# A change to a kernel

A Trainium2 kernel in raw Bass. Each change is traced through the code before it is run; then its result is given, and at the end why.

## The inputs

The reference program's inputs, by name, type and shape:

~~~text
x: float32 [8, 128, 256]
ctx_2048: float32 [8, 128, 256]
L0_xattn_wq: float32 [256, 2048]
L0_xattn_wk: float32 [256, 512]
L0_xattn_wv: float32 [256, 512]
L0_xattn_wo: float32 [2048, 256]
L0_xattn_wk_ctx: float32 [256, 512]
L0_xattn_wv_ctx: float32 [256, 512]
L0_xattn_q_norm_w: float32 [128]
L0_xattn_k_norm_w: float32 [128]
L0_ffn_gate: float32 [8, 256]
L0_ffn_expert_bias: float32 [8]
L0_ffn_w1: float32 [8, 128, 256]
L0_ffn_w2: float32 [8, 256, 128]
L0_ffn_w3: float32 [8, 128, 256]
L0_ffn_shared_w1: float32 [128, 256]
L0_ffn_shared_w2: float32 [256, 128]
L0_ffn_shared_w3: float32 [128, 256]
~~~

## The kernel

This version passes the check below. Parts that the changes do not touch are left out, as marked.

~~~python
from contextlib import ExitStack
import concourse.bass as bass
from concourse import mybir
ALU = mybir.AluOpType
ACT = mybir.ActivationFunctionType
AX_X = mybir.AxisListType.X
F32 = mybir.dt.float32
BF16 = mybir.dt.bfloat16
FP16 = mybir.dt.float16
P = 128
ROPE_THETA = 10000.0
LN_EPS = 1e-5
# ... lines 13 to 24 left out
def seen(eng, sem, count):
    if isinstance(count, int) and count <= 0:
        return
    eng.wait_ge(sem, count)
# ... lines 29 to 32 left out
def xattn_moe_kernel(nc, x, ctx, wq, wk, wv, wo, wk_ctx, wv_ctx, q_norm_w, k_norm_w,
                     gate, expert_bias, w1, w2, w3, sh_w1, sh_w2, sh_w3, cos, sin_signed, out):
    B, L, D = x.shape
# ... lines 36 to 46 left out
    with ExitStack() as stack:
# ... lines 48 to 51 left out
        x_all = sb("x_all", [P, B, D])
        xn2_all = sb("xn2_all", [P, B, D])
# ... lines 54 to 91 left out
        ln_mv = sb("ln_mv", [P, 2])
        ln_ve = sb("ln_ve", [P, 1])
        ln_r1 = sb("ln_r1", [P, 1])
        ln_rs = sb("ln_rs", [P, 1])
        ln2_st = sb("ln2_st", [P, 6])
        ln2_mv = sb("ln2_mv", [P, 2])
        ln2_ve = sb("ln2_ve", [P, 1])
        ln2_rs = sb("ln2_rs", [P, 1])
        xs = sb("xs", [P, D])
# ... lines 101 to 127 left out
        k_t1 = sb("k_t1", [P, G * P])
        k_t2 = sb("k_t2", [P, G * P])
        k_sum = sb("k_sum", [P, G * P])
# ... lines 131 to 175 left out
        xb_homes = (spare[:, 3072:3584], spare[:, 3584:4096], k_sum[:], k_rot[:])
        xbT_homes = (spare[:, 2048:2560], spare[:, 2560:3072], k_t1[:], k_t2[:], kc_n[:], q_t1[:])
# ... lines 178 to 223 left out
        ln_rstd = sem("ln_rstd")
        ln_xs = sem("ln_xs")
        ln_hi = sem("ln_hi")
        ln_lo = sem("ln_lo")
# ... lines 228 to 245 left out
        k_t12 = sem("k_t12")
        k_added = sem("k_added")
        k_norm = sem("k_norm")
# ... lines 249 to 281 left out
        l2_stat = sem("l2_stat")
        l2_aggr = sem("l2_aggr")
        l2_var = sem("l2_var")
        l2_rstd = sem("l2_rstd")
        l2_done = sem("l2_done")
# ... lines 287 to 322 left out
        def tile_of(k, t):
            n, e = k // E, k % E
            return (xb[k % NB][:, :, t, :], xn2_all[:, n * TT + t, :].rearrange("p (c d) -> p c d", c=DC),
# ... lines 326 to 332 left out
        def _(sp):
            xt = x.rearrange("b l d -> l b d")
            sp.dma_start(x_all[:, 0:1, :], xt[:, 0:1, :]).then_inc(d_x0, 16)
# ... lines 336 to 349 left out
            sp.dma_start(x_all[:, 1:B, :], xt[:, 1:B, :]).then_inc(d_x, 16)
# ... lines 351 to 384 left out
            with sp.Fori(6, B) as b:
                next_ctx(b)
            for k in range(E * NT):
                for scaled in (e_scaled, e_scaled2, e_scaled3):
                    sp.wait_ge(scaled, k + 1)
                seen(sp, e_up, k - NX + 1)
                sp.dma_start_transpose(xbT[k % NX].rearrange("p c (t n) -> p (c t) n", t=TT),
                                       xb[k % NB].rearrange("p c t d -> p (c t d)")).then_inc(d_xbT[k % NX], 16)
            with sp.Fori(0, B // 2) as i:
                sp.wait_ge(y_added, i + 1)
                sp.dma_start(out.rearrange("b l d -> l b d")[:, bass.ds(i * 2, 2), :],
                             x_all[:, bass.ds(i * 2, 2), :]).then_inc(d_out, 16)
            sp.wait_ge(d_out, 16 * (B // 2))
        @block.scalar
        def _(act):
# ... lines 400 to 405 left out
            def ln_high(nb):
                act.wait_ge(ln_xs, nb + 1)
                seen(act, in_turned, nb)
                copy(x_hi[:], xs[:]).then_inc(ln_hi, 1)
# ... lines 410 to 429 left out
            def kc_squares(nb):
                seen(act, kc_mean, nb)
                squares(turn, kc_ss, kc_junk, kc_proj, nb + 1, float(P) ** -0.5, kc_sq)
            def k_squares(nb):
                seen(act, k_mean, nb)
                squares(proj[1], k_ss, k_junk, k_t12, nb + 1, float(P) ** -0.5, k_sq)
            def q_squares(b, g):
                u = G * b + g
                seen(act, q_mean, u - 1)
# ... lines 439 to 442 left out
            def kc_scale(nb):
                act.wait_ge(kc_root, nb + 1)
                seen(act, kc_turned, nb)
# ... lines 446 to 455 left out
            def vc_copy(b):
                act.wait_ge(vc_proj, b + 1)
                seen(act, pv_done, G * b)
                copy(v_hi[:, 0, :], proj[1][:], V_SCALE / CW).then_inc(vc_high, 1)
            def v_copy(b):
                act.wait_ge(v_proj, b + 1)
                seen(act, pv_done, G * b)
                copy(v_hi[:, 1, :], turn[:], V_SCALE / XW).then_inc(v_high, 1)
            def exps(b, g, between=()):
                u = G * b + g
                act.wait_ge(s_bias, u + 1)
                seen(act, p_turned, u)
# ... lines 468 to 518 left out
            def row(b, first, last):
                for g in range(G):
# ... lines 521 to 523 left out
                    if g == 1 and first:
                        ln_high(b + 1)
                    if g or not first:
                        p_copy(u - 1)
                    exps(b, g, (kc_copy, k_copy) if g == 3 and not last else ())
                    if g == 1 and not first and not last:
# ... lines 530 to 534 left out
                    if first and g == 3:
# ... lines 536 to 540 left out
                    if (g or not first) and not (g == 3 and last):
# ... lines 542 to 552 left out
                    if first and g == 1:
                        wo_split(0)
                        wo_split(1)
                    if first and g == 2:
                        wo_split(2)
            row(0, True, False)
            with act.Fori(1, B - 1) as b:
                row(b, False, False)
            row(B - 1, False, True)
            def turned(dst, bank, made, signal, blocks="p e c n -> p (e c n)"):
                act.wait_ge(made, 1)
                copy(dst.rearrange(blocks), bank).then_inc(signal, 1)
            def gate_exp(n):
                act.wait_ge(g_logit, n + 1)
                nc.scalar.activation(flat(r_exp[:, n * TT:(n + 1) * TT, :]), gate_ps[n], ACT.Exp,
                                     scale=-1.0).then_inc(g_exp, 1)
            def e_scale(k):
                act.wait_ge(g_weight, k // E + 1)
                if k >= NB:
                    token_turned(act, k - NB)
                dst, src, w = tile_of(k, 0)
                copy(dst, src, w).then_inc(e_scaled3, 1)
            def e_act(k):
                act.wait_ge(e_up, k + 1)
                if k >= 2:
                    act.wait_ge(e_hid, k - 1)
                nc.scalar.activation(silu_e[:, k % 2, :], up_banks(k)[0], ACT.Silu).then_inc(e_silu, 1)
            o_copy(G * B - 2, G - 2)
            gate_exp(0)
            turned(sh13T[:], turn[:], t_sh13, r_sh13, "p a c n -> p (a c n)")
            xn_copy(2)
            p_copy(G * B - 1)
            o_copy(G * B - 1, G - 1)
            for k in range(LEAD):
                e_scale(k)
            for n in range(NT):
                act.wait_ge(sh_up, n + 1)
                seen(act, sh_hid, n)
                nc.scalar.activation(silu_s, shared_banks(n)[0], ACT.Silu).then_inc(sh_silu, 1)
                if n == 0:
                    xn_copy(3)
                e_act(E * n)
                if n == 0:
                    e_act(1)
                    gate_exp(1)
                for k in range(E * n, E * (n + 1)):
                    if k + 1 < E * (n + 1) and k:
                        e_act(k + 1)
                    if k + LEAD < E * NT:
                        e_scale(k + LEAD)
        @block.gpsimd
        def _(pool):
            nc.gpsimd.memset(ident[:], 0.0)
            nc.gpsimd.memset(ident16[:], 0.0)
            nc.gpsimd.memset(identb[:], 0.0)
            nc.gpsimd.memset(causal[:], 0.0)
            nc.gpsimd.memset(eps_q[:], RMS_EPS * P * (Q_SCALE * K_SCALE) ** 2)
            nc.gpsimd.memset(eps_k[:], RMS_EPS * XW ** 2)
            nc.gpsimd.memset(eps_kc[:], RMS_EPS * CW ** 2)
            nc.gpsimd.memset(eps_ln[:], LN_EPS)
            nc.gpsimd.memset(scale_x[:], X_SCALE)
            nc.gpsimd.memset(scale_w[:], W_SCALE)
            nc.gpsimd.memset(power[:], -0.5).then_inc(c_zero, 1)
            pool.wait_ge(c_zero, 1)
            for m in (ident, ident16, identb):
                nc.gpsimd.affine_select(out=m[:], in_=m[:], compare_op=ALU.not_equal, fill=1.0, base=0,
                                        pattern=[[-1, P]], channel_multiplier=1)
            nc.gpsimd.affine_select(out=causal[:], in_=causal[:], compare_op=ALU.is_ge, fill=MASKED, base=0,
                                    pattern=[[-1, P]], channel_multiplier=1).then_inc(c_ready, 1)
            def rstd(mv, ve, rs, aggr, var, root, count):
                pool.wait_ge(aggr, count)
                nc.gpsimd.tensor_tensor(ve[:], mv[:, 1:2], eps_ln[:], ALU.add).then_inc(var, 1)
                pool.wait_ge(var, count)
                nc.gpsimd.tensor_tensor(rs[:], ve[:], power[:, 0:1], ALU.pow).then_inc(root, 1)
            def inv_rms(ss, me, r, eps, summed, mean, root, count):
                pool.wait_ge(summed, count)
                nc.gpsimd.tensor_tensor(me, ss, eps[:], ALU.add).then_inc(mean, 1)
                pool.wait_ge(mean, count)
                nc.gpsimd.tensor_tensor(r, me, power[:], ALU.pow).then_inc(root, 1)
            def ln_root(nb):
                seen(pool, ln_xs, nb)
# ... lines 634 to 639 stand in the diff
                nc.gpsimd.tensor_tensor(x_lo[:], xs[:], x_hi[:], ALU.subtract).then_inc(ln_lo, 1)
# ... lines 641 to 652 stand in the diff
                seen(pool, k_turned, nb)
                nc.gpsimd.tensor_tensor(k_rot[:].rearrange("p (g d) -> p g d", g=G),
                                        k_sum[:].rearrange("p (g d) -> p g d", g=G),
                                        k_r[:].unsqueeze(2).broadcast_to([P, G, P]), ALU.mult).then_inc(k_norm, 1)
            def q_roots(b, g):
                u = G * b + g
                seen(pool, s_exp, u - 3)
                inv_rms(q_ss[:, g, :], q_me[:, g, :], q_r[:, g, :], eps_q, q_sq, q_mean, q_root, u + 1)
            def q_add(b, g):
                u = G * b + g
                pool.wait_ge(q_t12, u + 1)
                seen(pool, q_turned, u)
                nc.gpsimd.tensor_tensor(q_rot[:], q_t1[:], q_t2[:], ALU.add).then_inc(q_added, 1)
            ln_root(0)
            ln_low(0)
            pool.wait_ge(d_tab, 64)
            HW = P // 2
            for w, c, s in ((kw_sb, k_cos, k_sin), (qw_sb, q_cos, q_sin)):
                nc.gpsimd.tensor_tensor(c[:], cos_sb[:], w[:], ALU.mult)
                nc.gpsimd.tensor_tensor(s[:, 0:HW], sin_sb[:, 0:HW], w[:, HW:P], ALU.mult)
                nc.gpsimd.tensor_tensor(s[:, HW:P], sin_sb[:, HW:P], w[:, 0:HW], ALU.mult).then_inc(c_tab, 1)
            kc_roots(0)
            k_roots(0)
            k_scale(0)
            q_add(0, 0)
            q_roots(0, 0)
            q_add(0, 1)
            q_roots(0, 1)
            nc.gpsimd.memset(lower[:], 1.0).then_inc(c_low0, 1)
            pool.wait_ge(c_low0, 1)
            nc.gpsimd.affine_select(out=lower[:], in_=lower[:], compare_op=ALU.is_gt, fill=0.0, base=0,
                                    pattern=[[1, E], [-1, E]], channel_multiplier=0).then_inc(c_low, 1)
            def row(b, first, last, cast=None):
                for g in range(G):
                    if g == 1 and not last:
                        ln_low(b + 1)
                    if (g in (0, 3) or first) and ahead_of(b, g, 2, last):
# ... lines 690 to 695 stand in the diff
                        if g in (1, 2) and not first:
                            q_add(*ahead_of(b, g, 2, last))
                        if g != 2:
# ... lines 699 to 707 stand in the diff
                    if first and g == 1:
                        pool.wait_ge(d_wo, 16)
                        nc.gpsimd.tensor_tensor(wo32[:, own_wo, :], wo32[:, own_wo, :],
                                                scale_w[:].unsqueeze(2).broadcast_to([P, H // 2, D]),
                                                ALU.mult).then_inc(wo_scaled, 1)
                    if first and g == 3:
                        pool.wait_ge(wo_high, 4)
                        nc.gpsimd.tensor_tensor(wo_lo[:, own_wo, :], wo32[:, own_wo, :], wo_hi[:, own_wo, :],
                                                ALU.subtract).then_inc(wo_low2, 1)
                    if cast:
                        for i in cast_slots[g]:
                            cast(i)
            row(0, True, False)
            cast_slots = ((0,), (1,), (), (2, 3))
            quarter = E // 4
            w2_32 = w1_32[:].rearrange("p e (c h) -> p e c h", c=DC)
            def cast_to(dst, src, loaded, signal):
                def quarter_cast(i):
                    if i == 0:
                        pool.wait_ge(loaded, 16)
                    e = slice(i * quarter, (i + 1) * quarter)
                    nc.gpsimd.tensor_copy(dst[:, e], src[:, e]).then_inc(signal, 1)
                return quarter_cast
# ... lines 731 to 737 stand in the diff
                n, e = k // E, k % E
                pool.wait_ge(g_weight, n + 1)
                if k >= NB:
                    token_turned(pool, k - NB)
                tiles = slice(n * TT + TV, (n + 1) * TT)
                nc.gpsimd.tensor_tensor(xb[k % NB][:, :, TV:TT, :].rearrange("p c t d -> p t c d"),
                                        xn2_all[:, tiles, :].rearrange("p t (c d) -> p t c d", c=DC),
                                        weight[:, tiles, e:e + 1].unsqueeze(3).broadcast_to([P, TT - TV, DC, P]),
                                        ALU.mult).then_inc(e_scaled2, 1)
            for k in range(3):
                e_scale(k)
            l2_root(B - 1)
            for k in range(3, E):
                e_scale(k)
            pool.wait_ge(l2_done, B)
            for k in range(E, E * NT):
                e_scale(k)
        @block.vector
        def _(dve):
            def ln_stats(nb):
                dve.wait_ge(d_x0 if isinstance(nb, int) and nb == 0 else d_x, 16)
                nc.vector.bn_stats(ln_st[:], x_all[:, nb, :]).then_inc(ln_stat, 1)
            def ln_gather(nb):
                nc.vector.bn_aggr(ln_mv[:], ln_st[:]).then_inc(ln_aggr, 1)
            def ln_scale(nb):
                dve.wait_ge(ln_rstd, nb + 1)
                seen(dve, ln_lo, nb)
                nc.vector.tensor_scalar(xs[:], x_all[:, nb, :], ln_mv[:, 0:1], ln_rs[:, 0:1],
                                        ALU.subtract, ALU.mult).then_inc(ln_xs, 1)
            def split_low(src, hi, lo, made):
                dve.wait_ge(w_hi, made)
                nc.vector.scalar_tensor_tensor(out=lo, in0=src, scalar=W_SCALE, in1=hi, op0=ALU.mult,
                                               op1=ALU.subtract).then_inc(w_lo, 1)
            def rotate(bank, t1, t2, c, s, signal):
                v = bank[:].rearrange("p (h d) -> p h d", d=P)
                halves = bank[:].rearrange("p (h s d) -> p h s d", s=2, d=P // 2)
                nc.vector.tensor_tensor(t1[:].rearrange("p (h d) -> p h d", d=P), v,
                                        c[:].unsqueeze(1).broadcast_to([P, 4, P]), ALU.mult)
                nc.vector.tensor_tensor(
                    t2[:].rearrange("p (h s d) -> p h s d", s=2, d=P // 2), halves[:, :, ::-1, :],
                    s[:].rearrange("p (s d) -> p s d", s=2).unsqueeze(1).broadcast_to([P, 4, 2, P // 2]),
                    ALU.mult).then_inc(signal, 1)
            def low(lo, src, scale, hi):
                return nc.vector.scalar_tensor_tensor(out=lo, in0=src, scalar=scale, in1=hi, op0=ALU.mult,
                                                      op1=ALU.subtract)
            def cT_low(nb):
                dve.wait_ge(cT_high, nb)
                low(flat(cT_lo[:]), turn[:, 256:512], C_SCALE, flat(cT_hi[:])).then_inc(cT_ready, 1)
            def wc_split(i):
                src, hi, lo = ((wkc, wkc_hi, wkc_lo), (wvc, wvc_hi[:], wvc_lo[:]))[i]
                dve.wait_ge(wc_high, i + 1)
                low(lo, src[:], W_SCALE, hi).then_inc(wc_low, 1)
            def kc_low(nb):
                dve.wait_ge(kc_high, nb + 1)
                low(kT_lo[:, :, 0, :], turn[:].rearrange("p (g t) -> p g t", g=G), kw_scaled[:],
                    kT_hi[:, :, 0, :]).then_inc(kc_ready, 1)
            def k_low(nb):
                dve.wait_ge(k_high, nb + 1)
                low(kT_lo[:, :, 1, :], proj[0][:].rearrange("p (g t) -> p g t", g=G), K_SCALE,
                    kT_hi[:, :, 1, :]).then_inc(k_ready, 1)
            def q_low(b, g):
                dve.wait_ge(q_high, G * b + g + 1)
                low(qT_lo[:], turn[:], Q_SCALE / XW, qT_hi[:]).then_inc(q_ready, 1)
            def vc_low(b):
                dve.wait_ge(vc_high, b + 1)
                low(v_lo[:, 0, :], proj[1][:], V_SCALE / CW, v_hi[:, 0, :]).then_inc(vc_ready, 1)
            def v_low(b):
                dve.wait_ge(v_high, b + 1)
                low(v_lo[:, 1, :], turn[:], V_SCALE / XW, v_hi[:, 1, :]).then_inc(v_ready, 1)
            def o_low(u, g):
                dve.wait_ge(o_high, u + 1)
                low(oT_lo[:, g, :], o_ps[:], O_SCALE / (P_SCALE * V_SCALE), oT_hi[:, g, :]).then_inc(o_ready, 1)
            def wo_split(i):
                dve.wait_ge(wo_high, i + 1)
                heads = slice(i * quarter_heads, (i + 1) * quarter_heads)
                low(wo_lo[:, heads, :], wo32[:, heads, :], W_SCALE, wo_hi[:, heads, :]).then_inc(wo_low, 1)
            def k_turn(nb):
                dve.wait_ge(k_proj, nb + 1)
                seen(dve, k_added, nb)
                rotate(proj[1], k_t1, k_t2, k_cos, k_sin, k_t12)
            def k_add(nb):
                dve.wait_ge(k_t12, nb + 1)
                seen(dve, k_norm, nb)
                nc.vector.tensor_tensor(k_sum[:], k_t1[:], k_t2[:], ALU.add).then_inc(k_added, 1)
            def q_turn(b, g):
                u = G * b + g
                dve.wait_ge(q_proj, u + 1)
                seen(dve, q_added, u)
                rotate(proj[g % 2], q_t1, q_t2, q_cos, q_sin, q_t12)
# ... lines 827 to 832 stand in the diff
                seen(dve, s_exp, u)
                nc.vector.tensor_tensor(nbias[:], nmax[:], q_r[:, g, :], ALU.mult).then_inc(s_bias, 1)
            def normalise(b, g):
                u = G * b + g
                dve.wait_ge(s_exp, u + 1)
                nc.vector.reciprocal(rden[:], den[:]).then_inc(s_rden, 1)
                dve.wait_ge(s_rden, u + 1)
                for h in range(R):
                    last = nc.vector.tensor_scalar(probs[:, h, :], probs[:, h, :], rden[:, h:h + 1], None, ALU.mult)
                last.then_inc(s_probs, 1)
            def p_low(u):
                for a in range(2):
                    dve.wait_ge(p_high, 2 * u + 1 + a)
                    low(pT_lo[:, a, :], pt_ps[:, a, :], P_SCALE, pT_hi[:, a, :]).then_inc(p_ready, 1)
            def residual(b):
                dve.wait_ge(wo_done, b + 1)
                nc.vector.scalar_tensor_tensor(out=x_all[:, b, :], in0=proj[0][:, 0:D],
                                               scalar=1.0 / (O_SCALE * W_SCALE), in1=x_all[:, b, :], op0=ALU.mult, op1=ALU.add).then_inc(x1_ready, 1)
                dve.wait_ge(d_x, 16)
                dve.wait_ge(x1_ready, b + 1)
                nc.vector.bn_stats(ln2_st[:], x_all[:, b, :]).then_inc(l2_stat, 1)
                dve.wait_ge(d_x, 16)
                dve.wait_ge(l2_stat, b + 1)
# ... lines 856 to 861 stand in the diff
                dve.wait_ge(n_turned[i], 1)
                nc.vector.tensor_copy(xn2T[:, :, i * 2 * P:(i + 1) * 2 * P],
                                      xn2_banks[i].rearrange("p (c t) -> p c t", c=DC)).then_inc(n_ready[i], 1)
            ln_stats(0)
            dve.wait_ge(ln_stat, 1)
            ln_gather(0)
            ln_scale(0)
            split_low(wk32[:], wk_hi[:], wk_lo[:], 1)
            split_low(wq32[:, :, 0:GW], wq_hi[:, :, 0:GW], wq_lo[:, :, 0:GW], 2)
            wc_split(0)
            dve.wait_ge(c_tab, 2)
            k_turn(0)
            k_add(0)
            split_low(wq32[:, :, GW:2 * GW], wq_hi[:, :, GW:2 * GW], wq_lo[:, :, GW:2 * GW], 3)
            q_turn(0, 0)
            dve.wait_ge(c_kw, 1)
            kc_low(0)
            split_low(wq32[:, :, 2 * GW:3 * GW], wq_hi[:, :, 2 * GW:3 * GW], wq_lo[:, :, 2 * GW:3 * GW], 4)
            k_low(0)
            q_low(0, 0)
            q_turn(0, 1)
            split_low(wq32[:, :, 3 * GW:4 * GW], wq_hi[:, :, 3 * GW:4 * GW], wq_lo[:, :, 3 * GW:4 * GW], 5)
            dve.wait_ge(d_x, 16)
# ... lines 885 to 892 stand in the diff
                    if first and g == 0:
# ... lines 894 to 905 stand in the diff
                        ln_stats(b + 1)
                        dve.wait_ge(ln_stat, b + 2)
                    if g == 2 and last:
                        xn_copy(0)
                    if g == 3 and not last:
                        kc_low(b + 1)
                        k_low(b + 1)
                    normalise(b, g)
                    if g == 3 and first:
                        wo_split(1)
                    if g == 2 and not last:
                        k_turn(b + 1)
                    if g == 0 and not last:
                        ln_gather(b + 1)
                    if g == 1 and not first:
                        residual(b - 1)
                    if g == 1 and first:
                        wc_split(1)
                    if g == 1 and not last:
                        cT_low(b + 1)
                    if g == 0:
# ... lines 927 to 934 stand in the diff
            with dve.Fori(1, B - 1) as b:
                row(b, False, False)
            row(B - 1, False, True)
            steps = [0]
            def then_wait(ins):
                steps[0] += 1
                ins.then_inc(g_step, 1)
                dve.wait_ge(g_step, steps[0])
            def router(n, part):
                ts = slice(n * TT, (n + 1) * TT)
                if part == 0:
                    dve.wait_ge(g_exp, n + 1)
                    then_wait(nc.vector.tensor_scalar(r_den[:, ts], r_exp[:, ts], 1.0, None, ALU.add))
                    then_wait(nc.vector.reciprocal(score[:, ts], r_den[:, ts]))
                    then_wait(nc.vector.tensor_tensor(key[:, ts], score[:, ts],
                                                      bias_sb[:].unsqueeze(1).broadcast_to([P, TT, E]), ALU.add))
                if part == 1:
                    rival = key[:, ts].unsqueeze(2).broadcast_to([P, TT, E, E])
                    own = key[:, ts].unsqueeze(3).broadcast_to([P, TT, E, E])
                    nc.vector.tensor_tensor(tied[:, ts], rival, own, ALU.is_equal)
                    then_wait(nc.vector.tensor_tensor(ahead[:, ts], rival, own, ALU.is_gt))
                if part == 2:
                    then_wait(nc.vector.tensor_tensor(tied[:, ts], tied[:, ts],
                                                      lower[:].unsqueeze(1).broadcast_to([P, TT, E, E]), ALU.mult))
                    then_wait(nc.vector.tensor_tensor(ahead[:, ts], ahead[:, ts], tied[:, ts], ALU.add))
                if part == 3:
                    then_wait(nc.vector.tensor_reduce(rank[:, ts], ahead[:, ts], AX_X, ALU.add))
                    nc.vector.scalar_tensor_tensor(out=weight[:, ts], in0=rank[:, ts], scalar=TOP_K - 0.5,
                                                   in1=score[:, ts], op0=ALU.is_lt,
                                                   op1=ALU.mult).then_inc(g_weight, 1)
            def e_scale(k):
                dve.wait_ge(g_weight, k // E + 1)
                if k >= NB:
                    token_turned(dve, k - NB)
                dst, src, w = tile_of(k, 1)
                nc.vector.tensor_scalar(dst, src, w, None, ALU.mult).then_inc(e_scaled, 1)
            def e_hidden(k):
                dve.wait_ge(e_silu, k + 1)
                seen(dve, e_down, k - 1)
                nc.vector.tensor_tensor(hid_e[:, k % 2, :], up_banks(k)[1], silu_e[:, k % 2, :],
                                        ALU.mult).then_inc(e_hid, 1)
            dve.wait_ge(c_low, 1)
            dve.wait_ge(d_sh, 80)
            router(0, 0)
            router(0, 1)
            p_low(G * B - 1)
            router(0, 2)
            router(0, 3)
# ... lines 983 to 988 stand in the diff
            e_scale(3)
            e_scale(4)
            for n in range(NT):
                dve.wait_ge(sh_silu, n + 1)
                nc.vector.tensor_tensor(hid_s, shared_banks(n)[1], silu_s, ALU.mult).then_inc(sh_hid, 1)
                for k in range(E * n, E * (n + 1)):
                    e_hidden(k)
                    if k == 1:
                        router(1, 0)
                    if 1 <= k < 4:
                        router(1, k)
                    if k + LEAD < E * NT:
                        e_scale(k + LEAD)
                dve.wait_ge(e_down, E * (n + 1))
                for i in range(2):
                    rows = slice(n * TT + 2 * i, n * TT + 2 * i + 2)
                    nc.vector.tensor_tensor(x_all[:, rows, :], proj[i][:].rearrange("p (t d) -> p t d", d=D),
                                            x_all[:, rows, :], ALU.add).then_inc(y_added, 1)
        @block.tensor
        def _(pe):
            def project(bank, hi, lo, cols, signal):
                n = 0
                for a, w in ((0, hi), (0, lo), (1, hi)):
                    for c in range(DC):
                        last = nc.tensor.matmul(bank[:], xT[:, a, c, :], w[:, c, cols], start=(n == 0),
                                                stop=(n == 3 * DC - 1))
                        n += 1
                last.then_inc(signal, 1)
            def project_ctx(b, bank, w, hi, lo, signal):
                if isinstance(b, int) and b == 0:
                    terms = ((cT, w),)
                else:
                    terms = ((cT_hi, hi), (cT_hi, lo), (cT_lo, hi))
                for i, (a, w) in enumerate(terms):
                    for c in range(DC):
                        last = nc.tensor.matmul(bank[:], a[:, c, :], w[:, c, :], start=(i == 0 and c == 0),
                                                stop=(i == len(terms) - 1 and c == DC - 1))
                last.then_inc(signal, 1)
            def turn_inputs(nb):
                pe.wait_ge(ln_lo, nb + 1)
                pe.wait_ge(ln_hi, nb + 1)
                pe.wait_ge(d_ctx, 16 * (nb + 1))
                seen(pe, q_ready, G * nb - 1)
                x16 = turn[:, 0:256].bitcast(FP16)
                for a, src in enumerate((x_hi, x_lo)):
                    for c in range(DC):
                        nc.tensor.transpose(x16[:, (a * DC + c) * P:(a * DC + c + 1) * P],
                                            src[:, c * P:(c + 1) * P], ident16[:])
                for c in range(DC):
                    last = nc.tensor.transpose(turn[:, 256 + c * P:256 + (c + 1) * P], ctx_b[:, c * P:(c + 1) * P],
                                               ident[:])
                last.then_inc(in_turned, 1)
            def kc(nb):
                pe.wait_ge(cT_ready, nb + 1)
                seen(pe, q_ready, G * nb)
                if not (isinstance(nb, int) and nb == 0):
                    pe.wait_ge(wc_low, 1)
                project_ctx(nb, turn, wkc, wkc_hi, wkc_lo, kc_proj)
            def kc_turn(nb):
                if isinstance(nb, int) and nb == 0:
                    pe.wait_ge(kc_norm, 1)
                else:
                    pe.wait_ge(q_ready, G * nb + 1)
                for g in range(G):
                    last = nc.tensor.transpose(turn[:, g * P:(g + 1) * P], kc_n[:, g * P:(g + 1) * P], ident[:])
                last.then_inc(kc_turned, 1)
            def k(nb):
                pe.wait_ge(xT_ready, nb + 1)
                seen(pe, q_sq, G * nb)
                project(proj[1], wk_hi, wk_lo, slice(0, G * P), k_proj)
            def k_turn(nb):
                pe.wait_ge(k_norm, nb + 1)
                pe.wait_ge(q_sq, G * nb + 1)
                for g in range(G):
                    last = nc.tensor.transpose(proj[0][:, g * P:(g + 1) * P], k_rot[:, g * P:(g + 1) * P], ident[:])
                last.then_inc(k_turned, 1)
            def q(b, g):
                if g == 0:
                    pe.wait_ge(xT_ready, b + 1)
                    seen(pe, q_sq, G * b - 1)
                    seen(pe, x1_ready, b - 1)
# ... lines 1070 to 1104 left out
            def scores(b, g):
# ... lines 1106 to 1114 left out
                for pair in range(2):
                    seen(pe, (s_exp_half, s_exp)[pair], u)
# ... lines 1117 to 1131 left out
            def turn_probs(b, g):
                u = G * b + g - 1
                pe.wait_ge(s_probs, u + 1)
                seen(pe, p_ready, 2 * u)
# ... lines 1136 to 1140 left out
            def mix(u, g):
                seen(pe, o_ready, u)
# ... lines 1143 to 1187 left out
            def turn_xn2(i, free):
                pe.wait_ge(*free)
                pe.wait_ge(l2_done, 2 * i + 2)
                for c in range(DC):
                    for t in range(2):
                        last = nc.tensor.transpose(xn2_banks[i][:, (2 * c + t) * P:(2 * c + t + 1) * P],
                                                   xn2_all[:, 2 * i + t, c * P:(c + 1) * P], ident[:])
# ... lines 1195 to 1226 left out
            def row(b, first, last):
                for g in range(G):
# ... lines 1229 to 1232 left out
                    if g or not first:
                        turn_probs(b, g)
                    if first and g < 2:
# ... lines 1236 to 1244 left out
                    if g == 0:
                        vc(b)
                        if not first:
# ... lines 1248 to 1251 left out
                    if g == 1:
                        if not first:
# ... lines 1254 to 1269 left out
            with pe.Fori(1, B - 1) as b:
# ... lines 1271 to 1308 left out
            def shared_down(n):
# ... lines 1310 to 1312 left out
                seen(pe, y_added, 2 * n)
# ... lines 1314 to 1362 left out
~~~

## The check

Each version is built for the chip and then run in the instruction-level simulator with its race detector on. The run must end, and the outputs must be finite and agree with the reference within bounds. A version can fail by a data race, a semaphore race, a deadlock, NaN or inf, wrong values, a read of memory that it has not written, or a refusal by the build. The simulator fills memory that was never written with NaN and refuses most reads of bytes that still belong to an earlier tile.

## Change 1, to the kernel above

~~~diff
--- before.py
+++ after.py
@@ -634,6 +634,11 @@
                 rstd(ln_mv, ln_ve, ln_r1, ln_aggr, ln_var, ln_root1, nb + 1)
                 pool.wait_ge(ln_root1, nb + 1)
                 nc.gpsimd.tensor_tensor(ln_rs[:], ln_r1[:], scale_x[:], ALU.mult).then_inc(ln_rstd, 1)
+            def ln_scale(nb):
+                pool.wait_ge(ln_rstd, nb + 1)
+                seen(pool, ln_lo, nb)
+                nc.gpsimd.tensor_scalar(xs[:], x_all[:, nb, :], ln_mv[:, 0:1], ln_rs[:, 0:1],
+                                        ALU.subtract, ALU.mult).then_inc(ln_xs, 1)
             def ln_low(nb):
                 pool.wait_ge(ln_hi, nb + 1)
                 seen(pool, in_turned, nb)
@@ -641,12 +646,20 @@
             def l2_root(b):
                 seen(pool, l2_done, b)
                 rstd(ln2_mv, ln2_ve, ln2_rs, l2_aggr, l2_var, l2_rstd, b + 1)
+            def second_norm(b):
+                pool.wait_ge(l2_rstd, b + 1)
+                nc.gpsimd.tensor_scalar(xn2_all[:, b, :], x_all[:, b, :], ln2_mv[:, 0:1], ln2_rs[:, 0:1],
+                                        ALU.subtract, ALU.mult).then_inc(l2_done, 1)
             def kc_roots(nb):
                 seen(pool, kc_norm, nb)
                 inv_rms(kc_ss[:], kc_me[:], kc_r[:], eps_kc, kc_sq, kc_mean, kc_root, nb + 1)
             def k_roots(nb):
                 seen(pool, k_norm, nb)
                 inv_rms(k_ss[:], k_me[:], k_r[:], eps_k, k_sq, k_mean, k_root, nb + 1)
+            def k_add(nb):
+                pool.wait_ge(k_t12, nb + 1)
+                seen(pool, k_norm, nb)
+                nc.gpsimd.tensor_tensor(k_sum[:], k_t1[:], k_t2[:], ALU.add).then_inc(k_added, 1)
             def k_scale(nb):
                 pool.wait_ge(k_added, nb + 1)
                 pool.wait_ge(k_root, nb + 1)
@@ -690,6 +703,7 @@
                         q_add(*ahead_of(b, g, 2, last))
                     if g == 0 and first:
                         ln_root(b + 1)
+                        ln_scale(b + 1)
                     if g == 2 and not last:
                         kc_roots(b + 1)
                     if ahead_of(b, g, 2, last):
@@ -699,9 +713,12 @@
                             q_roots(*ahead_of(b, g, 2, last))
                     if g == 0 and not first and not last:
                         ln_root(b + 1)
+                        ln_scale(b + 1)
                     if g == 1 and not first:
                         l2_root(b - 1)
+                        second_norm(b - 1)
                     if g == 2 and not last:
+                        k_add(b + 1)
                         k_roots(b + 1)
                         k_scale(b + 1)
                         q_roots(b + 1, 0)
@@ -731,7 +748,7 @@
             row(1, False, False, cast_to(w1_b, w1_32, d_w1, w1_cast))
             row(2, False, False, cast_to(w3_b, w1_32, d_w3, w3_cast))
             row(3, False, False, cast_to(w2_b, w2_32, d_w2, w2_cast))
-            with pool.Fori(4, B - 1) as b:
+            for b in range(4, B - 1):
                 row(b, False, False)
             row(B - 1, False, True)
             def e_scale(k):
@@ -827,6 +844,10 @@
             def scores_max(b, g):
                 u = G * b + g
                 dve.wait_ge(s_done, u + 1)
+                if g == 0:
+                    dve.wait_ge(ln_xs, b + 1)
+                if g == 1:
+                    seen(dve, l2_done, b - 1)
                 nc.vector.tensor_reduce(nmax[:], sc_ps[:], AX_X, ALU.max, negate=True).then_inc(s_max, 1)
                 dve.wait_ge(s_max, u + 1)
                 dve.wait_ge(q_root, u + 1)
@@ -856,6 +877,7 @@
                 nc.vector.bn_aggr(ln2_mv[:], ln2_st[:]).then_inc(l2_aggr, 1)
             def second_norm(b):
                 dve.wait_ge(l2_rstd, b + 1)
+                seen(dve, l2_done, b)
                 nc.vector.tensor_scalar(xn2_all[:, b, :], x_all[:, b, :], ln2_mv[:, 0:1], ln2_rs[:, 0:1],
                                         ALU.subtract, ALU.mult).then_inc(l2_done, 1)
             def xn_copy(i):
@@ -885,8 +907,6 @@
             def row(b, first, last):
                 for g in range(G):
                     u = G * b + g
-                    if g == 1 and first:
-                        ln_scale(b + 1)
                     scores_max(b, g)
                     if g == 3 and first:
                         wo_split(0)
@@ -894,12 +914,8 @@
                         split_low(wv32[:], wv_hi[:], wv_lo[:], G + 2)
                     if ahead_of(b, g, 1, last):
                         q_low(*ahead_of(b, g, 1, last))
-                    if g == 1 and not first and not last:
-                        ln_scale(b + 1)
                     if g or not first:
                         p_low(u - 1)
-                    if g == 2 and not first:
-                        second_norm(b - 1)
                     if ahead_of(b, g, 2, last):
                         q_turn(*ahead_of(b, g, 2, last))
                     if g == 0 and not last:
@@ -927,8 +943,6 @@
                         v_low(b)
                     if g or not first:
                         o_low(u - 1, (g - 1) % G)
-                    if g == 2 and not last:
-                        k_add(b + 1)
                     if g == 0:
                         vc_low(b)
             row(0, True, False)
@@ -983,6 +997,7 @@
             o_low(G * B - 1, G - 1)
             e_scale(0)
             e_scale(1)
+            dve.wait_ge(l2_done, B - 1)
             residual(B - 1)
             e_scale(2)
             second_norm(B - 1)
~~~

### Trace

1. The hunks in order.
   - Pool gains `ln_scale`, which reads `x_all`, `ln_mv` and `ln_rs`, writes `xs` and increments `ln_xs`.
   - Pool gains `second_norm` (`x_all`, `ln2_mv`, `ln2_rs` to `xn2_all`, `l2_done`) and `k_add` (`k_t1`, `k_t2` to `k_sum`, `k_added`).
   - Pool's `row` calls `ln_scale(b + 1)` after `ln_root(b + 1)`, `second_norm(b - 1)` after `l2_root(b - 1)`, and `k_add(b + 1)` before `k_roots(b + 1)`.
   - `pool.Fori(4, B - 1)` becomes a Python `range`.
   - DVE `scores_max` gains waits on `ln_xs` (g 0) and `l2_done` (g 1). DVE `second_norm` gains `seen(dve, l2_done, b)`.
   - DVE's row loses `ln_scale`, `second_norm` and `k_add`. The tail gains `dve.wait_ge(l2_done, B - 1)`.

2. Operand legality. Each new Pool operand is an SBUF tensor: `xs`, `x_all`, `ln_mv`, `ln_rs`, `xn2_all`, `ln2_mv`, `ln2_rs`, `k_sum`, `k_t1`, `k_t2`. The Trainium skill's PSUM page forbids GpSimd any PSUM operand; none appears. `ln_mv[:, 0:1]` and `ln_rs[:, 0:1]` are `[P, 1]` per-partition scalars of one declared form. The opcodes are ordinary elementwise subtract and multiply and, in `k_add`, add. Nothing here points to a build refusal.

3. `ln_scale` inputs, nb = 1. Does Pool see `x_all[:, 1, :]` loaded, though it never waits on `d_x`? DVE does `dve.wait_ge(d_x, 16)` before `bn_stats`, waits `ln_stat` 2, then `bn_aggr` increments `ln_aggr`. `rstd` on Pool does `pool.wait_ge(aggr, count)` with count 2. The chain DMA, DVE, Pool is complete, and it also covers `ln_mv`. `ln_rs` is made on Pool and `pool.wait_ge(ln_rstd, nb + 1)` stands between, which the GPSIMD page requires between dependent Pool instructions if different cores touch the bytes.

4. `xs` reuse. Can Pool overwrite `xs` for nb while ACT still copies `xs` of nb-1? `seen(pool, ln_lo, nb)` needs `ln_low(nb - 1)` complete, and that one did `pool.wait_ge(ln_hi, nb)`, which ACT raises after `copy(x_hi[:], xs[:])`. Both readers are finished. The next `ln_low` reads `xs` only after `ln_hi`, itself after `ln_xs`.

5. `ln_mv` and `x_all` overwrites, the DVE side. Removing `ln_scale` from DVE removes its wait on `ln_rstd`. What now holds `ln_gather(b + 1)` until Pool has read `ln_mv` for b? In row b at g 0, `scores_max` runs first with `dve.wait_ge(ln_xs, b + 1)`, so `ln_scale(b)` is complete, and it followed both `rstd` reads. `ln_gather(b + 1)` comes after in the same g. The same wait covers `residual(b)`, which writes `x_all[:, b, :]` at row b+1, g 1. For b = 0, count 1 comes from DVE's own `ln_scale(0)`; for b = 1, from Pool in row 0 g 0; for b = 7 (taking B = 8), from Pool in row 6 g 0. All are raised before DVE needs them.

6. `ln_xs` has two incrementing engines. DVE adds 1 once; Pool's first increment follows `ln_root(1)`, which begins with `seen(pool, ln_xs, nb)`, 1 here. The increments are therefore ordered, and no wait can be met by either one.

7. `second_norm` on Pool, b-1 = 0 in row 1. `l2_root(0)` waits `l2_aggr` 1. DVE's `residual(0)` writes `x_all[:, 0, :]`, waits `x1_ready`, runs `bn_stats`, waits `l2_stat`, runs `bn_aggr`. Hence `x_all` and `ln2_mv` are ready. `pool.wait_ge(l2_rstd, b + 1)` covers `ln2_rs`, and `l2_root(1)` waits `l2_done` 1 before rewriting it.

8. `ln2_mv` rewrite. `residual(b)` runs in row b+1 g 1 and must follow Pool's `second_norm(b - 1)`, the increment that makes `l2_done` b. `scores_max(b + 1, 1)` waits `seen(dve, l2_done, b)`. Row 1 gives 0, row 2 gives 1, row 7 gives 6; `residual(6)` needs 6. The count is exact. `residual(7)` stands in the tail and needs 7: `dve.wait_ge(l2_done, B - 1)` supplies it.

9. `l2_done` across two engines. Pool raises 1 to 7, DVE raises 8 after a wait for 7, so the order is fixed. Pool's tail `l2_root(7)` and DVE's `second_norm(7)` meet at `l2_rstd` 8. PE's `turn_xn2` waits 2, 4, 6, 8 remain meaningful. Pool waits `l2_done` 8 before the second half of its `e_scale` calls.

10. Readers of `xn2_all` outside PE. `e_scale` on ACT, DVE and Pool waits only `g_weight`. For n = 0 the weights follow `g_exp`, from gate logits whose feeding matmuls lie in omitted lines; the transposes wait `l2_done` 4, and those writes are Pool's in rows 1 to 4. The DVE reads of tile 1 are no longer on the writer's engine, but row 7's `scores_max` at g 1 already waited `l2_done` 6, so tile 1 is certainly complete. For n = 1 the later tail wait of 7 covers tile 5.

11. `y_added` writes on DVE overwrite `x_all` rows that Pool read in `second_norm`. DVE's wait for 7 in the tail precedes them; row 7 was normalised by DVE itself. The line closes it.

12. `k_add` on Pool, nb = 1. `pool.wait_ge(k_t12, 2)` follows DVE's second rotate product. Is `k_t1`, whose instruction has no increment, also complete? The PSUM page gives VectorE's queue as strict FIFO, and the vector page says the next op does not start until the pipe empties, save the unheld case. In the rotate both products write to SBUF from the one PSUM bank, and the second carries the signal. `q_add` on Pool consumes an identical pair by `q_t12`. That parallel proves nothing about silicon, but in-order completion on one queue leaves no printed path for an exposed `k_t1`.

13. `k_t1` and `k_sum` reuse. DVE `k_turn(nb)` waits `seen(dve, k_added, nb)`, now Pool's completion of the reads. Pool's write of `k_sum` waits `k_norm` nb, after `k_scale(nb - 1)` read it; `k_scale` waits `k_added` nb+1. DVE's single `k_added` is passed by Pool's `k_scale(0)` wait before Pool adds the second. In the tail `k_sum` and `k_t1` become expert buffers; `k_norm` leads through the PE transpose and ACT to DVE's `k_low`, so the old accesses are finished.

14. Deadlock at row b, g 2. Pool waits `k_t12` b+2 before `k_roots`. DVE's `k_turn(b + 1)` follows `normalise(b, 2)` and needs `k_proj` and `k_added` b+1 from Pool's previous row. `q_turn` ahead needs `q_added` of earlier units. None of these stands behind Pool's `k_add(b + 1)`. PE's `k` waits `xT_ready` and `q_sq`, whose inputs come from Pool's g 1 and earlier work.

15. Deadlock at g 0 and g 1. Pool's `ln_scale` adds waits on its own earlier `ln_rstd` and `ln_lo`; `ln_root` already blocked at that place for `ln_aggr`. `second_norm` likewise adds only Pool's own `l2_rstd`. DVE's new `l2_done` wait asks for a Pool instruction one row back. No cycle forms.

16. Unrolled loop. `range(4, 7)` gives rows 4, 5, 6, with integer `b` as rows 1 to 3 already had; `cast` is None, so no cast repeats. Every count is the same integer as the loop would produce.

17. Weighing. The riskiest new access is Pool's read of `ln2_mv` in `second_norm` against DVE's next `bn_aggr`; `seen(dve, l2_done, b - 1)` in `scores_max` and the tail wait close it. `ln_mv` is closed by `dve.wait_ge(ln_xs, b + 1)`. Remaining doubt lies in omitted allocations and PE waits. The forecast is a pass.

Verdict before the run: it passes the check (chance of passing: 87 in 100).

### Result

The version passed the check. It also gave the right result on a Trainium2 chip.

## Why change 1 passed

A near version failed with a data race:

~~~text
RaceCondition: Single-core race (core 0)
WRITE(ln2_mv) without proper synchronization with prior op READ(ln2_mv) which is Pool instruction #243, but this WRITE is only synchronized with Pool instructions through #242.
Prior Instruction I-1278 :  PL TensorTensor wait:S[l2_aggr]>=7 out=[dt.float32@ln2_ve_set:[[1, 128], [1, 1]]] in=[dt.float32@ln2_mv_set+1:[[2, 128], [1, 1]], dt.float32@eps_ln_set:[[1, 128], [1, 1]]] op=AluOpType.add  update:S[l2_var]++1
Current Instruction I-1831 : DVE BNStatsAggregate wait:S[l2_stat]>=8 out=[dt.float32@ln2_mv_set:[[2, 128], [1, 2]]] in=[dt.float32@ln2_st_set:[[6, 128], [1, 6]]]  update:S[l2_aggr]++1
~~~

From that version to this one:

~~~diff
--- before.py
+++ after.py
@@ -998,4 +998,5 @@
             e_scale(0)
             e_scale(1)
+            dve.wait_ge(l2_done, B - 1)
             residual(B - 1)
             e_scale(2)
~~~

The version holds because every DVE `bn_aggr` into `ln2_mv` now follows Pool's reads of the previous statistics. Pool reads `ln2_mv` in `rstd` (the `ve` add) and in the moved `second_norm(b)`, whose completion raises `l2_done` to b + 1.

Inside the rows, `seen(dve, l2_done, b - 1)` in `scores_max` at g 1 stands before `residual(b - 1)`. Row 7 waits for 6 and then runs `residual(6)`.

`residual(7)` stands in the tail, past any such wait, and needs 7. The line `dve.wait_ge(l2_done, B - 1)` gives exactly that, since B is 8.

The near version lacks only this line. Its message names I-1278, which waits `l2_aggr` 7 and so is the add of `l2_root(6)`, against I-1831, the `bn_aggr` that waits `l2_stat` 8, inside `residual(7)`. DVE was ordered only through Pool #242, one instruction short of the read. The wait in DVE's `second_norm(B - 1)` comes after that write, too late.

The rule comes from the code and the message: a write must be synchronized with the other engine's last read, here by a wait on the count that the completion of that read raises. While DVE ran every `second_norm` itself, its own `dve.wait_ge(l2_rstd, b + 1)` followed Pool's read and ordered the next `bn_aggr`.

The trace in hindsight. The forecast was right. Step 8 decided it: `residual(7)` needs `l2_done` 7 and the tail wait supplies it; step 17 named the same overwrite, though the read that the message names is the earlier one, the `rstd` add, and not the one in `second_norm`. The near run confirms that this line is needed.

Step 5 is false in "both `rstd` reads": `rstd` reads `ln_mv` once, in the `ve` add, and the other Pool read is in `ln_scale` itself. The order it argues stands.

Step 10 is false in "waits only `g_weight`": for `k >= NB` each `e_scale` also calls `token_turned`. Its tile counts stand.

Step 14 is false in "`k_added` b+1 from Pool's previous row" for row 0: there the count is 1, raised by DVE's own `k_add(0)`. For the same reason step 13's "now Pool's completion of the reads" does not hold for nb = 1.

Steps 10, 13 and 14 lean partly on left-out PE and ACT lines. The pass settles for the checker the doubt about omitted allocations and PE waits; the correct chip run adds one good result. Step 12's ordering of the two rotate products rests on queue order and the pipe flush.

To carry over. When the last reader of a shared statistics buffer moves to another engine, find every later overwrite, including the one in code after the loop, and check that it waits for the count raised by that reader's last iteration before it.
